# A change to a kernel

A Trainium2 kernel in raw Bass. Each change is traced through the code before it is run; then its result is given, and at the end why.

## The inputs

From the reference program:

~~~python
kernel_name = 'mk_flamingo_gated_d1_seqx_r2_539c44'
~~~

The reference program's inputs, by name, type and shape:

~~~text
x: float32 [16, 256, 2048]
ctx_4096: float32 [16, 256, 2048]
g_xattn: float32 [1]
g_ffn: float32 [1]
L0_xattn_Wq: float32 [256, 256]
L0_xattn_bq: float32 [256]
L0_xattn_Wk: float32 [256, 256]
L0_xattn_bk: float32 [256]
L0_xattn_Wv: float32 [256, 256]
L0_xattn_bv: float32 [256]
L0_xattn_Wo: float32 [256, 256]
L0_xattn_bo: float32 [256]
L0_ffn_router_weight: float32 [64, 2048]
L0_ffn_router_bias: float32 [64]
L0_ffn_expert_bias: float32 [64, 2048]
~~~

## The kernel

This version passes the check below. Parts that the changes do not touch are left out, as marked.

~~~python
from contextlib import ExitStack
import concourse.bass as bass
from concourse import mybir
F32 = mybir.dt.float32
F32R = mybir.dt.float32r
BF16 = mybir.dt.bfloat16
F16 = mybir.dt.float16
I32 = mybir.dt.int32
ALU = mybir.AluOpType
ACT = mybir.ActivationFunctionType
AX = mybir.AxisListType.X
P = 128
SUB = 32
HPG = 4
WINDOW = 16
LEFT = WINDOW // 2
KEYS = 48
CHUNK = 512
NB = CHUNK // SUB
HALF = NB // 2
UNITS = 4
EPS = 1e-5
# ... lines 23 to 30 stand in the diff
    G = C // P
    NCH = T // CHUNK
    N = B * NCH
    E = wrT.shape[1]
    TB = CHUNK // P
    HD = C // 8
    SCALE = float(HD) ** -0.5
    assert HD == SUB and G == 2 and NCH == 4 and HPG * HD == P and B % 2 == 0
    with ExitStack() as stack:
        def sb(name, shape, dt=F32):
            return stack.enter_context(nc.sbuf_tensor(name, shape, dt))
        def bank(name):
            return stack.enter_context(nc.psum_tensor(name, [P, 512], F32))
        def sem(name):
            return stack.enter_context(nc.semaphore(name))
        x_in = sb("x_in", [P, G, T])
        x_hi = sb("x_hi", [P, G, CHUNK], F32R)
        x_lo = sb("x_lo", [P, G, CHUNK], F32R)
        c_in = sb("c_in", [P, G, CHUNK])
        c_hi = sb("c_hi", [P, G, CHUNK], F32R)
        c_lo = sb("c_lo", [P, G, CHUNK], F32R)
        x_res = sb("x_res", [P, G, CHUNK])
        wq_raw = sb("wq_raw", [P, G, C])
        w_hi = {k: sb(f"w{k}_hi", [P, G, C], F32R) for k in "qkvo"}
# ... lines 55 to 68 stand in the diff
        att_hi = sb("att_hi", [P, G, CHUNK], F32R)
# ... lines 70 to 76 stand in the diff
        ident_b = sb("ident_b", [P, P], BF16)
        mask = sb("mask", [P, HALF, KEYS], BF16)
        wr_sum = sb("wr_sum", [P, E])
        rb = sb("rb", [P, E])
# ... lines 81 to 83 left out
        st_in = sb("st_in", [P, G, NCH, 6])
        st_x1 = sb("st_x1", [P, G, NCH, 6])
# ... lines 86 to 88 left out
        rs_in = sb("rs_in", [P, G])
        rs_x1 = sb("rs_x1", [P, G])
        nt = sb("nt", [P, G])
        pad = sb("pad", [P, 6])
        pool_pad = sb("pool_pad", [P, 1])
        neg_mean_in = sb("neg_mean_in", [P, G])
        neg_mean_x1 = sb("neg_mean_x1", [P, G])
        neg_max = sb("neg_max", [P, UNITS, HALF])
        p_sum = sb("p_sum", [P, UNITS, HALF])
        p_inv = sb("p_inv", [P, UNITS, HALF])
        lg = sb("lg", [P, G, 2, E])
# ... lines 100 to 105 left out
        wd = sb("wd", [P, G, E + 1])
        wd_t = sb("wd_t", [E + 1, G, P])
        ps_s = [bank(f"ps_s{i}") for i in range(2)]
        ps_a = [bank(f"ps_a{i}") for i in range(G)]
        ps_j = [bank(f"ps_j{i}") for i in range(2)]
        ps_t = bank("ps_t")
        ps_r = bank("ps_r")
        ctx_in = sem("ctx_in")
        x_ld = [sem(f"x_ld{i}") for i in range(NCH)]
        res_in = sem("res_in")
        out_st = [sem(f"out_st{i}") for i in range(G)]
        w_ld = sem("w_ld")
        r_ld = sem("r_ld")
        consts = sem("consts")
        zeros = sem("zeros")
        w_high = sem("w_high")
        w_low = sem("w_low")
# ... lines 123 to 125 left out
        av_mm = sem("av_mm")
# ... lines 127 to 129 left out
        v_mm = sem("v_mm")
# ... lines 131 to 134 left out
        mix_mm = sem("mix_mm")
        xh_rdy = sem("xh_rdy")
# ... lines 137 to 147 stand in the diff
        wt_rdy = sem("wt_rdy")
        wqh_rdy = sem("wqh_rdy")
# ... lines 150 to 158 stand in the diff
        su_rdy = sem("su_rdy")
        iv_rdy = sem("iv_rdy")
# ... lines 161 to 179 left out
        def done(per, b, c, off, i):
            return b * (per * NCH) + (per * (c + off) + i + 1)
        def live(b, c, off):
            return not isinstance(b, int) or 0 <= NCH * b + c + off < N
# ... lines 184 to 187 left out
        def seq(b):
            return not isinstance(b, int) or 0 <= b < B
        def need(eng, s, value):
            if not isinstance(value, int) or value > 0:
                eng.wait_ge(s, value)
        def walk(eng, step):
# ... lines 194 to 198 left out
            with eng.Fori(2, B - 3, 2) as b:
                for c in range(NCH):
                    step(b, c, 0)
                for c in range(NCH):
                    step(b + 1, c, 1)
            for b in range(B - 2, B + 1):
                for c in range(NCH):
                    step(b, c, b % 2)
        def place(c, off):
            return (c + off) % NCH, (c + off) // NCH
        def cols(ch):
            return slice(ch * CHUNK, (ch + 1) * CHUNK)
        def part(words, k):
# ... lines 212 to 239 stand in the diff
                        need(sp, x1_rdy[g], done(1, b, c, -1, 0))
                    sp.dma_start(x_res[:], rows_in).then_inc(res_in, 16)
                if live(b, c, 3) and live(b, c, 2):
                    ch, db = place(c, 3)
                    rows_in = address(ctx[b + db, :, cols(ch)].rearrange("(g p) t -> p g t", g=G))
                    need(sp, cl_rdy, done(1, b, c, 2, 0))
                    sp.dma_start(c_in[:], rows_in).then_inc(ctx_in, 16)
                if live(b, c, 5) and live(b, c, 1):
                    ch, db = place(c, 5)
                    rows_in = address(x[b + db, :, cols(ch)].rearrange("(g p) t -> p g t", g=G))
                    need(sp, xl_rdy, done(1, b, c, 1, 0))
                    sp.dma_start(x_in[:, :, cols(ch)], rows_in).then_inc(x_ld[ch], 16)
                if finishing(b, c):
# ... lines 253 to 255 left out
                    sp.dma_start(rows_out, x1[1 - par][:, g, :]).then_inc(out_st[g], 16)
            walk(sp, step)
            for g in range(G):
                sp.wait_ge(out_st[g], 16 * (B + 1))
            sp.wait_ge(w_ld, 16 * 10)
            sp.wait_ge(r_ld, 16 * 3)
        @block.gpsimd
        def _(pool):
            pool.memset(ident[:], 0.0).then_inc(consts, 1)
            pool.memset(ident_b[:], 0.0).then_inc(consts, 1)
            pool.memset(mask[:], 0.0).then_inc(consts, 1)
            pool.wait_ge(consts, 3)
            pool.affine_select(out=ident[:], in_=ident[:], compare_op=ALU.not_equal, fill=1.0, base=0,
                               pattern=[[-1, P]], channel_multiplier=1).then_inc(consts, 1)
            pool.affine_select(out=ident_b[:], in_=ident_b[:], compare_op=ALU.not_equal, fill=1.0, base=0,
                               pattern=[[-1, P]], channel_multiplier=1).then_inc(consts, 1)
            pool.wait_ge(consts, 5)
            for h in range(HPG):
                m = mask[SUB * h:SUB * (h + 1)]
                pool.affine_select(out=m, in_=m, compare_op=ALU.is_ge, fill=NEG, base=0,
                                   pattern=[[0, HALF], [1, KEYS]], channel_multiplier=-1).then_inc(consts, 1)
                pool.wait_ge(consts, 6 + 2 * h)
# ... lines 278 to 289 stand in the diff
            def inverse_root(chain, base, mv, rs, neg_mean, ready):
                k = [0]
                def link(ins):
                    k[0] += 1
                    ins.then_inc(chain, 1)
                    pool.wait_ge(chain, base + k[0])
                    pool.tensor_tensor(pool_pad[:], ident[:, 0:1], ident[:, 0:1], ALU.mult)
                link(pool.tensor_scalar(half_var[:], mv[:, :, 1], EPS, None, ALU.add))
                link(pool.tensor_scalar(rs[:].bitcast(I32), half_var[:].bitcast(I32), -0.5, float(RSQRT_SEED),
                                       ALU.mult, ALU.add))
# ... lines 300 to 306 left out
                pool.tensor_scalar(neg_mean[:], mv[:, :, 0], -1.0, None, ALU.mult).then_inc(ready, 1)
# ... lines 308 to 311 left out
            def step(b, c, par):
# ... lines 313 to 316 left out
                def x_low():
                    ch, _ = place(c, 1)
                    need(pool, xh_rdy, done(1, b, c, 1, 0))
                    pool.tensor_tensor(x_lo[:], x_in[:, :, cols(ch)], x_hi[:], ALU.subtract).then_inc(xl_rdy, 1)
                if live(b, c, 2):
                    need(pool, ch_rdy, done(1, b, c, 2, 0))
                    pool.tensor_tensor(c_lo[:], c_in[:], c_hi[:], ALU.subtract).then_inc(cl_rdy, 1)
                if live(b, c, 1) and c < 3:
                    x_low()
                if live(b, c, -1):
                    pch, db = place(c, -1)
                    rows = x1[(par if db == 0 else 1 - par)][:, 1, cols(pch)]
                    need(pool, ob_rdy, done(1, b, c, -1, 0))
                    need(pool, res_in, done(1, b, c, -1, 0) * 16)
                    pool.tensor_tensor(rows, rows, x_res[:, 1], ALU.add).then_inc(x1_rdy[1], 1)
                def normalise(u):
                    need(pool, iv_rdy, done(UNITS, b, c, 0, u))
                    pool.tensor_tensor(score[:, u], score[:, u],
                                       p_inv[:, u, :].unsqueeze(2).to_broadcast([P, HALF, KEYS]),
                                       ALU.mult).then_inc(pm_rdy, 1)
                def low(u):
# ... lines 338 to 343 stand in the diff
                    low(0)
                    low(1)
                if live(b, c, 1) and c == 3:
                    x_low()
                if live(b, c, 0):
# ... lines 349 to 354 stand in the diff
                    pool.tensor_tensor(pool_pad[:], ident[:, 0:1], ident[:, 0:1], ALU.mult)
                    inverse_root(root2, (b - 1) * NEWTON, mv_x1, rs_x1, neg_mean_x1, ln2_rdy)
            walk(pool, step)
        @block.scalar
        def _(act):
            act.wait_ge(w_ld, 16 * 10)
# ... lines 361 to 377 stand in the diff
                    for h in range(HPG):
                        r = slice(SUB * h, SUB * (h + 1))
                        act.activation(q_diag[r, g, :, r], ps_s[g][r, :].rearrange("p (n i) -> p n i", i=SUB),
                                       ACT.Identity, bias=bias["q"][r, g:g + 1]).then_inc(q_rdy, 1)
# ... lines 382 to 391 left out
                def centre():
                    ch, db = place(c, 1)
                    need(act, x_ld[ch], (b + db + 1) * 16)
                    need(act, ln1_rdy, b + db + 1)
                    for g in range(G):
                        act.activation(x_in[:, g, cols(ch)], x_in[:, g, cols(ch)], ACT.Identity,
                                       bias=neg_mean_in[:, g:g + 1]).then_inc(xc_rdy, 1)
                def x_high():
                    ch, _ = place(c, 1)
                    need(act, xc_rdy, done(2, b, c, 1, 1))
                    need(act, q_mm, done(2, b, c, 0, 1))
                    act.activation(x_hi[:], x_in[:, :, cols(ch)], ACT.Copy).then_inc(xh_rdy, 1)
                def exponent(u):
                    need(act, sh_rdy, done(UNITS, b, c, 0, u))
                    act.activation(score[:, u], score[:, u], ACT.Exp, scale=SCALE).then_inc(e_rdy, 1)
                def high(u):
# ... lines 408 to 419 stand in the diff
                    need(act, ctx_in, done(1, b, c, 2, 0) * 16)
# ... lines 421 to 426 stand in the diff
                    exponent(1)
                def output_bias():
                    ch, db = place(c, -1)
                    buf = x1[(par if db == 0 else 1 - par)]
# ... lines 431 to 433 left out
                    act.activation(buf[:, 1, cols(ch)], ps_j[1][:], ACT.Identity,
                                   bias=bias["o"][:, 1:2]).then_inc(ob_rdy, 1)
# ... lines 436 to 442 left out
                if c == 2 and seq(b - 1):
                    need(act, wt_mm, b)
                    act.activation(wd_t[:], ps_t[0:E + 1, 0:G * P].rearrange("e (g p) -> e g p", g=G),
                                   ACT.Copy).then_inc(wt_rdy, 1)
                def copy_rows(g):
                    need(act, t_mm, done(2, b, c, -1, g))
                    need(act, r_mm, done(1, b, c, -2, 0))
# ... lines 450 to 460 stand in the diff
                    act.activation(keys[:, g, at], ps_j[g][:], ACT.Identity,
                                   bias=bias["k"][:, g:g + 1]).then_inc(k_rdy, 1)
                if live(b, c, 0):
                    exponent(2)
                    high(0)
                    exponent(3)
# ... lines 467 to 477 stand in the diff
                        for j in range(2):
                            act.activation(lg[:, g, j], lg[:, g, j], ACT.Exp, bias=neg_top[:, g:g + 1],
                                           accum_out=z_all[:, g, j:j + 1]).then_inc(le_rdy, 1)
                if c == 3 and seq(b + 1):
                    need(act, ln1_rdy, b + 2)
                    need(act, q_mm, done(2, b, c, 0, 1))
                    for g in range(G):
                        act.activation(w_hi["q"][:, g], wq_raw[:, g], ACT.Copy, scale=rs_in[:, g:g + 1]).then_inc(wqh_rdy, 1)
# ... lines 486 to 497 left out
        def _(dve):
            dve.memset(q_diag[:], 0.0).then_inc(zeros, 1)
# ... lines 500 to 516 stand in the diff
                need(dve, st1_rdy, b * (NCH * G) + NCH * G)
# ... lines 518 to 523 stand in the diff
                    stats_in(g, ch)
            aggregate_in(0)
            ROUTER = 12
# ... lines 527 to 546 stand in the diff
                    need(dve, s_mm, done(UNITS, b, c, 0, u))
                    dve.tensor_reduce(neg_max[:, u], scores_of(u), AX, ALU.max, negate=True).then_inc(mx_rdy, 1)
                def shift(u):
                    need(dve, mx_rdy, done(UNITS, b, c, 0, u))
                    need(dve, pl_rdy, done(UNITS, b, c, 0, u - SCORE_SLOTS))
                    dve.tensor_tensor(score[:, u], scores_of(u), neg_max[:, u, :].unsqueeze(2).to_broadcast([P, HALF, KEYS]),
                                      ALU.add).then_inc(sh_rdy, 1)
                def total(u):
                    need(dve, e_rdy, done(UNITS, b, c, 0, u))
                    dve.tensor_reduce(p_sum[:, u], score[:, u], AX, ALU.add).then_inc(su_rdy, 1)
                def invert(u):
                    need(dve, su_rdy, done(UNITS, b, c, 0, u))
                    dve.reciprocal(p_inv[:, u], p_sum[:, u]).then_inc(iv_rdy, 1)
# ... lines 560 to 564 left out
                def residual():
                    g = 0
                    ch, db = place(c, -1)
# ... lines 568 to 572 left out
                    dve.scalar_tensor_tensor(buf[:, g, cols(ch)], ps_j[g][:], bias["o"][:, g:g + 1], x_res[:, g],
                                             ALU.add, ALU.add).then_inc(x1_rdy[0], 1)
                def stats_x1(g):
                    ch, db = place(c, -1)
                    buf = x1[(par if db == 0 else 1 - par)]
                    need(dve, x1_rdy[g], done(1, b, c, -1, 0))
                    dve.bn_stats(st_x1[:, g, ch], buf[:, g, cols(ch)]).then_inc(st2_rdy, 1)
                def finish(j):
                    g, buf = c - 2, x1[1 - par]
# ... lines 582 to 623 stand in the diff
                    attention_low(1)
                if stats and c == 3:
                    aggregate_in(b + 1)
                if now:
                    largest(0)
                    shift(0)
# ... lines 630 to 640 stand in the diff
                    total(0)
                    largest(2)
# ... lines 643 to 665 stand in the diff
                    for g in range(G):
                        dve.bn_aggr(mv_x1[:, g], st_x1[:, g]).then_inc(aggr2, 1)
# ... lines 668 to 679 stand in the diff
                    finish(1)
                if c == 3 and seq(b + 1):
                    need(dve, wqh_rdy, (b + 2) * G)
# ... lines 683 to 693 stand in the diff
                        finish(k)
                for k in (0, 1):
                    if now:
# ... lines 697 to 699 left out
            def router_logits(b, stage):
                base = (b - 1) * ROUTER
                if stage == 0:
                    need(dve, r_mm, (b - 1) * NCH + NCH)
                    need(dve, ln2_rdy, b)
                    for g in range(G):
                        dve.scalar_tensor_tensor(wd[:, g, 0:E], wr_sum[:], neg_mean_x1[:, g:g + 1],
                                                 ps_r[:, g * E:(g + 1) * E], ALU.mult, ALU.add).then_inc(small, 1)
                if stage == 1:
                    dve.wait_ge(small, base + 2)
                    for g in range(G):
                        dve.scalar_tensor_tensor(lg[:, g, 0], wd[:, g, 0:E], rs_x1[:, g:g + 1], rb[:],
                                                 ALU.mult, ALU.add).then_inc(small, 1)
# ... lines 713 to 722 left out
            def router_weights(b, stage):
                base = (b - 1) * ROUTER
# ... lines 725 to 729 left out
                if stage == 1:
                    dve.wait_ge(small, base + 10)
                    dve.tensor_scalar(z_inv[:], z_inv[:], gate_f[:], None, ALU.mult).then_inc(small, 1)
                if stage == 2:
                    dve.wait_ge(small, base + 11)
                    dve.tensor_tensor(wd[:, :, 0:E], wd[:, :, 0:E], z_inv[:].unsqueeze(2).to_broadcast([P, G, E]),
                                      ALU.mult).then_inc(small, 1)
                if stage == 3:
                    dve.wait_ge(small, base + 12)
                    dve.tensor_reduce(w_sum[:], wd[:, :, 0:E], AX, ALU.add).then_inc(wsum_rdy, 1)
                if stage == 4:
                    need(dve, wsum_rdy, 3 * b - 2)
                    dve.tensor_tensor(w_sum[:], w_sum[:], rs_x1[:], ALU.mult).then_inc(wsum_rdy, 1)
                if stage == 5:
                    need(dve, wsum_rdy, 3 * b - 1)
                    dve.tensor_scalar(row_a[:], w_sum[:], 1.0, None, ALU.add).then_inc(wsum_rdy, 1)
                    dve.tensor_tensor(wd[:, :, E:E + 1].rearrange("p g o -> p (g o)"), w_sum[:], neg_mean_x1[:],
                                      ALU.mult).then_inc(wd_rdy, 1)
            walk(dve, step)
# ... lines 749 to 755 stand in the diff
                n = 0
                for w, v in terms:
                    for i in range(G):
                        ins = pe.matmul(dst[:], w[:, i, o], v[:, i], start=(n == 0), stop=(n == 2 * G + 1))
                        n += 1
                return ins
            def step(b, c, par):
                def mixture(j):
# ... lines 764 to 772 left out
                    pe.matmul(ps_a[j % 2][:], wd_t[:, g], ex[:, cols(j)], start=True, stop=True).then_inc(mix_mm, 1)
                def scores(u):
# ... lines 775 to 782 left out
                    for n in range(HALF):
                        tb = half * HALF + n
                        at = c * CHUNK + tb * SUB
                        ins = pe.matmul(s[:, n * KEYS:(n + 1) * KEYS], q_diag[:, g, tb], keys[:, g, at:at + KEYS],
                                        start=False, stop=(n == HALF - 1))
                    ins.then_inc(s_mm, 1)
                def output(g):
# ... lines 790 to 792 left out
                        need(pe, k_rdy, done(2, b, c, 1, g))
# ... lines 794 to 812 stand in the diff
                def queries():
# ... lines 814 to 835 left out
                if c == 2 and seq(b - 1):
                    need(pe, wd_rdy, b)
                    need(pe, xt_rdy, done(2, b, c, -2, 1) if live(b, c, -2) else 2 * N)
# ... lines 839 to 847 stand in the diff
                        need(pe, wt_rdy, b)
                    for k in range(TB):
                        t = ch * CHUNK + k * P
                        ins = pe.transpose(ps_t[:, k * P:(k + 1) * P], buf[:, g, t:t + P], ident[:])
                    ins.then_inc(t_mm, 1)
# ... lines 853 to 856 left out
                if live(b, c, -2):
                    ch, db = place(c, -2)
                    need(pe, xt_rdy, done(2, b, c, -2, 1))
                    if ch == 0:
                        need(pe, lg_rdy, b * G)
                        if isinstance(b, int) and b == 0:
                            need(pe, sum_rdy, 2)
                    for k in range(TB):
                        for g in range(G):
                            ins = pe.matmul(ps_r[:, g * E:(g + 1) * E], x1_t[:, g, k], wr[:, ch * TB + k],
                                            start=(ch == 0 and k == 0 and g == 0),
                                            stop=(ch == NCH - 1 and k == TB - 1), skip_group_check=True)
                    ins.then_inc(r_mm, 1)
# ... lines 870 to 875 stand in the diff
                            need(pe, ob_rdy if g else x1_rdy[0], done(1, b, c, -1, 0))
                        else:
                            need(pe, k_rdy, done(2, b, c, 1, g))
                        project(ps_j[g], "v", g, c_hi, c_lo).then_inc(v_mm, 1)
                if live(b, c, -1):
                    rows(1)
                if finishing(b, c):
                    mixture(0)
# ... lines 884 to 890 stand in the diff
                    mixture(3)
# ... lines 892 to 898 stand in the diff
    import numpy as np
# ... lines 900 to 903 left out
    col = lambda v: np.ascontiguousarray(v.reshape(2, 128).T)
    arrays = {
        "x_dram": a["x"], "ctx_dram": a["ctx_4096"], "g_xattn_dram": a["g_xattn"], "g_ffn_dram": a["g_ffn"],
        "wqT_dram": a["L0_xattn_Wq"].T, "bq_dram": col(a["L0_xattn_bq"]),
# ... lines 908 to 920 left out
~~~

## The check

Each version is built for the chip and then run in the instruction-level simulator with its race detector on. The run must end, and the outputs must be finite and agree with the reference within bounds. A version can fail by a data race, a semaphore race, a deadlock, NaN or inf, wrong values, a read of memory that it has not written, or a refusal by the build. The simulator fills memory that was never written with NaN and refuses most reads of bytes that still belong to an earlier tile.

## Change 1, to the kernel above

~~~diff
--- before.py
+++ after.py
@@ -23,8 +23,9 @@
 NEG = -1e30
 RSQRT_SEED = 0x5F3759DF
 SCORE_SLOTS = 4
-TOP = 2.0 ** 14
-TINY = 1e-30
+TOP = 2.0 ** 15
+BLKS = NB + 1
+WIN = CHUNK + SUB
 def gated_window_attention_and_router(nc, x, ctx, g_xattn, g_ffn, wqT, bq, wkT, bk, wvT, bv, woT, bo,
                                       wrT, rbias, experts, out):
     B, C, T = x.shape
@@ -55,14 +56,21 @@
         w_lo = {k: sb(f"w{k}_lo", [P, G, C], F32R) for k in "qkvo"}
         bias = {k: sb(f"b{k}_col", [P, G]) for k in "qkvo"}
         keys = sb("keys", [P, G, LEFT + T + LEFT])
-        values = sb("values", [P, G, LEFT + T + SUB - LEFT])
         q_diag = sb("q_diag", [P, G, NB, P])
-        v_pair = sb("v_pair", [P, G, CHUNK + SUB])
-        v_diag = sb("v_diag", [P, G, NB + 1, P])
-        v_max = sb("v_max", [P, G, NCH])
-        v_top = sb("v_top", [P, G])
-        v_unscale = sb("v_unscale", [P, 2, G])
-        v_scale = sb("v_scale", [P, G])
+        v_win = [sb(f"v_win{i}", [P, G, WIN]) for i in range(2)]
+        v_turn = sb("v_turn", [P, G, WIN])
+        v_diag = sb("v_diag", [P, G, P * BLKS])
+        wv_raw = sb("wv_raw", [P, G, C])
+        c_sq = sb("c_sq", [P, G, CHUNK])
+        sq = sb("sq", [P, 2, NCH])
+        w_sq = sb("w_sq", [P, 2])
+        w_norm = sb("w_norm", [P, 2])
+        c_sum = sb("c_sum", [P, 1])
+        v_root = sb("v_root", [P, 1])
+        v_scale = [sb(f"v_scale{i}", [P, 1]) for i in range(2)]
+        v_unscale = [sb(f"v_unscale{i}", [P, 1]) for i in range(2)]
+        v_bias = [sb(f"v_bias{i}", [P, G]) for i in range(2)]
+        all_ones = sb("all_ones", [P, P])
         score = sb("score", [P, SCORE_SLOTS, HALF, KEYS])
         prob = sb("prob", [P, 2, HALF, 2 * SUB])
         prob_t = sb("prob_t", [P, G, NB * 2 * SUB])
@@ -70,7 +78,6 @@
         att_lo = sb("att_lo", [P, G, CHUNK], F32R)
         x1 = [sb(f"x1_{i}", [P, G, T]) for i in range(2)]
         x1_t = sb("x1_t", [P, G, TB, P])
-        ones = x1_t[:, 0, 0, :]
         wr = sb("wr", [P, T // P, E])
         ex = sb("ex", [E + 1, T])
         ident = sb("ident", [P, P])
@@ -137,11 +144,25 @@
         ch_rdy = sem("ch_rdy")
         xc_rdy = sem("xc_rdy")
         vh_rdy = sem("vh_rdy")
+        sq_ld = sem("sq_ld")
+        sq0_ld = sem("sq0_ld")
+        sq_rdy = sem("sq_rdy")
+        sq_mm = sem("sq_mm")
+        wsq_mm = sem("wsq_mm")
+        wn_rdy = sem("wn_rdy")
+        wsq_rdy = sem("wsq_rdy")
+        sc_step = sem("sc_step")
+        sc_rdy = sem("sc_rdy")
+        wvh_rdy = sem("wvh_rdy")
+        wvl_rdy = sem("wvl_rdy")
+        halo_r = sem("halo_r")
+        halo_l = sem("halo_l")
+        vt_rdy = sem("vt_rdy")
+        vd_ld = [sem(f"vd_ld{g}") for g in range(G)]
         ph_rdy = sem("ph_rdy")
         ah_rdy = sem("ah_rdy")
         e_rdy = sem("e_rdy")
         q_rdy = sem("q_rdy")
-        v_rdy = sem("v_rdy")
         k_rdy = sem("k_rdy")
         xt_rdy = sem("xt_rdy")
         le_rdy = sem("le_rdy")
@@ -150,9 +171,6 @@
         ob_rdy = sem("ob_rdy")
         xl_rdy = sem("xl_rdy")
         al_rdy = sem("al_rdy")
-        vd_rdy = sem("vd_rdy")
-        vm_rdy = sem("vm_rdy")
-        vs_rdy = sem("vs_rdy")
         vl_rdy = sem("vl_rdy")
         mx_rdy = sem("mx_rdy")
         sh_rdy = sem("sh_rdy")
@@ -212,28 +230,48 @@
             v = words.bitcast(F16)
             axes = " ".join(f"a{i}" for i in range(len(v.shape) - 1))
             return v.rearrange(f"{axes} (n k) -> {axes} n k", k=2)[..., k]
+        def diag_part(words, g, j, k):
+            return words[:, g].bitcast(F16).rearrange("p (m j k) -> p j k m", j=BLKS, k=2)[:, j, k]
         block = stack.enter_context(nc.Block())
         @block.sync
         def _(sp):
             sp.dma_start(c_in[:], ctx[0, :, cols(0)].rearrange("(g p) t -> p g t", g=G)).then_inc(ctx_in, 16)
-            for i, w in enumerate((wkT, wvT, woT)):
+            for i, w in enumerate((wkT, woT)):
                 sp.dma_start(x1[1][:, :, i * C:(i + 1) * C], w.rearrange("(g p) o -> p g o", g=G)).then_inc(w_ld, 16)
+            sp.dma_start(wv_raw[:], wvT.rearrange("(g p) o -> p g o", g=G)).then_inc(w_ld, 16)
             sp.dma_start(wq_raw[:], wqT.rearrange("(g p) o -> p g o", g=G)).then_inc(w_ld, 16)
             for k, v in zip("qkvo", (bq, bk, bv, bo)):
                 sp.dma_start(bias[k][:], v).then_inc(w_ld, 16)
             sp.dma_start(gates[:, 0:1], g_xattn.partition_broadcast(P)).then_inc(w_ld, 16)
             sp.dma_start(gates[:, 1:2], g_ffn.partition_broadcast(P)).then_inc(w_ld, 16)
+            sp.dma_start(x1[0][:], ctx[0].rearrange("(g p) t -> p g t", g=G)).then_inc(sq0_ld, 16)
             for ch in range(NCH):
                 sp.dma_start(x_in[:, :, cols(ch)],
                              x[0, :, cols(ch)].rearrange("(g p) t -> p g t", g=G)).then_inc(x_ld[ch], 16)
+            sp.dma_start(c_sq[:], ctx[1, :, cols(0)].rearrange("(g p) t -> p g t", g=G)).then_inc(sq_ld, 16)
             sp.dma_start(rb[:], rbias.partition_broadcast(P)).then_inc(r_ld, 16)
             sp.dma_start(wr[:], wrT.rearrange("(n p) e -> p n e", p=P)).then_inc(r_ld, 16)
             sp.dma_start(ex[0:E, :], experts).then_inc(r_ld, 16)
+            sp.wait_ge(sq_rdy, NCH + 1)
+            sp.dma_start(c_sq[:], ctx[1, :, cols(1)].rearrange("(g p) t -> p g t", g=G)).then_inc(sq_ld, 16)
             def address(ap):
                 if not isinstance(ap.offset, int):
                     sp.to_reg(ap.offset * 4)
                 return ap
             def step(b, c, par):
+                if live(b, c, 0):
+                    need(sp, vt_rdy, done(G, b, c, 0, G - 1))
+                    for g in range(G):
+                        need(sp, av_mm, done(2, b, c, -1, g))
+                        for h in range(HPG):
+                            r = slice(SUB * h, SUB * (h + 1))
+                            sp.dma_start(v_diag[r, g, SUB * h * BLKS:SUB * (h + 1) * BLKS],
+                                         v_turn[r, g]).then_inc(vd_ld[g], 16)
+                if live(b, c, 8) and live(b, c, 2):
+                    ch, db = place(c, 8)
+                    rows_in = address(ctx[b + db, :, cols(ch)].rearrange("(g p) t -> p g t", g=G))
+                    need(sp, sq_rdy, done(1, b, c, 7, 0))
+                    sp.dma_start(c_sq[:], rows_in).then_inc(sq_ld, 16)
                 if live(b, c, 0):
                     rows_in = address(x[b, :, cols(c)].rearrange("(g p) t -> p g t", g=G))
                     for g in range(G):
@@ -278,12 +316,11 @@
                 pool.affine_select(out=m, in_=m, compare_op=ALU.is_ge, fill=NEG, base=WINDOW - 1,
                                    pattern=[[0, HALF], [-1, KEYS]], channel_multiplier=1).then_inc(consts, 1)
                 pool.wait_ge(consts, 7 + 2 * h)
-            pool.memset(ones, 1.0).then_inc(consts, 1)
-            for rows in (keys, values):
-                pool.memset(rows[:, :, 0:LEFT], 0.0).then_inc(zeros, 1)
-                pool.memset(rows[:, :, LEFT + T:], 0.0).then_inc(zeros, 1)
+            pool.memset(all_ones[:], 1.0).then_inc(consts, 1)
+            pool.memset(keys[:, :, 0:LEFT], 0.0).then_inc(zeros, 1)
+            pool.memset(keys[:, :, LEFT + T:], 0.0).then_inc(zeros, 1)
             pool.memset(prob[:], 0.0).then_inc(zeros, 1)
-            pool.wait_ge(zeros, 7)
+            pool.wait_ge(zeros, 5)
             pool.memset(ex[E:E + 1, :], 1.0).then_inc(consts, 1)
             pool.wait_ge(consts, 15)
             NEWTON = 15
@@ -338,6 +375,21 @@
                     need(pool, ph_rdy, done(UNITS, b, c, 0, u))
                     pool.tensor_tensor(part(prob[:, u % 2], 1)[:, :, 0:KEYS], score[:, u],
                                        part(prob[:, u % 2], 0)[:, :, 0:KEYS], ALU.subtract).then_inc(pl_rdy, 1)
+                def halo_right():
+                    rows = v_win[(c + 1) % 2][:, :, LEFT + CHUNK:]
+                    if c == 2:
+                        need(pool, vl_rdy, done(2, b, c, 1, 1))
+                        pool.memset(rows, 0.0).then_inc(halo_r, 1)
+                    else:
+                        need(pool, vl_rdy, done(2, b, c, 2, 1))
+                        pool.tensor_copy(rows, v_win[c % 2][:, :, LEFT:SUB]).then_inc(halo_r, 1)
+                def halo_left():
+                    rows = v_win[c % 2][:, :, 0:LEFT]
+                    need(pool, vl_rdy, done(2, b, c, 2, 1))
+                    if c == 2:
+                        pool.memset(rows, 0.0).then_inc(halo_l, 1)
+                    else:
+                        pool.tensor_copy(rows, v_win[(c + 1) % 2][:, :, CHUNK:CHUNK + LEFT]).then_inc(halo_l, 1)
                 if live(b, c, 0):
                     normalise(0)
                     normalise(1)
@@ -349,6 +401,11 @@
                     normalise(2)
                     normalise(3)
                     low(2)
+                if live(b, c, 1):
+                    halo_right()
+                if live(b, c, 2):
+                    halo_left()
+                if live(b, c, 0):
                     low(3)
                 if c == 0 and seq(b - 1):
                     need(pool, aggr2, b * (G + 1))
@@ -361,17 +418,29 @@
             act.activation(gate_a[:], gates[:, 0:1], ACT.Tanh).then_inc(gate_rdy, 1)
             act.activation(gate_f[:], gates[:, 1:2], ACT.Tanh).then_inc(gate_rdy, 1)
             act.wait_ge(gate_rdy, 3)
-            for i, k in enumerate("kvo"):
+            for i, k in enumerate("ko"):
                 act.activation(w_hi[k][:], x1[1][:, :, i * C:(i + 1) * C], ACT.Copy,
                                ).then_inc(w_high, 1)
-            act.wait_ge(zeros, 7)
+            act.activation(v_turn[:, :, 0:C], wv_raw[:], ACT.Square, accum_out=w_sq[:, 0:1]).then_inc(wsq_rdy, 1)
+            act.activation(x1_t[:, 0, 0, 0:G], bias["v"][:], ACT.Square, accum_out=w_sq[:, 1:2]).then_inc(wsq_rdy, 1)
+            act.wait_ge(sq0_ld, 16)
+            for ch in range(NCH):
+                rows = x1[0][:, :, cols(ch)]
+                act.activation(rows, rows, ACT.Square, accum_out=sq[:, 0, ch:ch + 1]).then_inc(sq_rdy, 1)
+            act.wait_ge(sq_ld, 16)
+            act.activation(c_sq[:], c_sq[:], ACT.Square, accum_out=sq[:, 1, 0:1]).then_inc(sq_rdy, 1)
+            act.wait_ge(zeros, 5)
+            def scale_values(b, q):
+                need(act, sc_rdy, b + 1)
+                act.activation(w_hi["v"][:], wv_raw[:], ACT.Copy, scale=v_scale[q][:]).then_inc(wvh_rdy, 1)
+            scale_values(0, 0)
             def step(b, c, par):
                 def attention_high(g):
                     need(act, av_mm, done(2, b, c, -1, g))
                     need(act, o_mm, done(2, b, c, -2, 1))
                     need(act, al_rdy, done(2, b, c, -2, g))
                     act.activation(att_hi[:, g], ps_a[g][:], ACT.Copy,
-                                   scale=v_unscale[:, (c - 1) % 2, g:g + 1]).then_inc(ah_rdy, 1)
+                                   scale=v_unscale[par if c else 1 - par][:]).then_inc(ah_rdy, 1)
                 def spread_queries(g):
                     need(act, q_mm, done(2, b, c, 0, g))
                     need(act, s_mm, done(UNITS, b, c, -1, UNITS - 1))
@@ -408,12 +477,9 @@
                     need(act, pm_rdy, done(UNITS, b, c, 0, u))
                     need(act, pt_rdy, done(UNITS, b, c, 0, u - 2))
                     act.activation(part(prob[:, u % 2], 0)[:, :, 0:KEYS], score[:, u], ACT.Copy).then_inc(ph_rdy, 1)
-                if live(b, c, 0):
-                    for g in range(G):
-                        if g == 0:
-                            need(act, vs_rdy, done(3, b, c, 0, 2))
-                        act.activation(part(v_pair[:, g], 0), values[:, g, c * CHUNK:(c + 1) * CHUNK + SUB],
-                                       ACT.Copy, scale=v_scale[:, g:g + 1]).then_inc(vh_rdy, 1)
+                if c == 2 and seq(b + 1) and live(b, c, 0):
+                    need(act, v_mm, done(2, b, c, 1, 1))
+                    scale_values(b + 1, 1 - par)
                 if live(b, c, 0):
                     exponent(0)
                 if live(b, c, 2):
@@ -421,6 +487,13 @@
                     need(act, k_mm, done(2, b, c, 1, 1))
                     need(act, cl_rdy, done(1, b, c, 1, 0))
                     act.activation(c_hi[:], c_in[:], ACT.Copy).then_inc(ch_rdy, 1)
+                if live(b, c, 7):
+                    need(act, sq_ld, done(1, b, c, 7, 0) * 16 - 64)
+                    if c == 1:
+                        need(act, sq_mm, b + 2)
+                    act.activation(c_sq[:], c_sq[:], ACT.Square,
+                                   accum_out=sq[:, (1 - par if c == 0 else par), (c + 3) % NCH:(c + 3) % NCH + 1]
+                                   ).then_inc(sq_rdy, 1)
                 if live(b, c, 1) and c < 3:
                     centre()
                 if live(b, c, 0):
@@ -450,11 +523,13 @@
                     act.activation(x1_t[:, g], ps_t[:].rearrange("p (k t) -> p k t", k=TB), ACT.Copy).then_inc(xt_rdy, 1)
                 ch, _ = place(c, 2)
                 at = slice(LEFT + ch * CHUNK, LEFT + (ch + 1) * CHUNK)
-                def copy_values(g):
+                def values_high(g):
+                    q = par if c < 2 else 1 - par
                     need(act, v_mm, done(2, b, c, 2, g))
-                    need(act, vl_rdy, done(2, b, c, -1, 1))
-                    act.activation(values[:, g, at], ps_j[g][:], ACT.Identity,
-                                   bias=bias["v"][:, g:g + 1]).then_inc(v_rdy, 1)
+                    need(act, vt_rdy, done(G, b, c, 0, g))
+                    need(act, halo_l, done(1, b, c, 1, 0))
+                    act.activation(part(v_win[c % 2][:, g, LEFT:LEFT + CHUNK], 0), ps_j[g][:], ACT.Identity,
+                                   bias=v_bias[q][:, g:g + 1]).then_inc(vh_rdy, 1)
                 def copy_keys(g):
                     need(act, k_mm, done(2, b, c, 2, g))
                     need(act, s_mm, done(UNITS, b, c, -1, UNITS - 1))
@@ -467,11 +542,11 @@
                 if live(b, c, -1):
                     copy_rows(0)
                 if live(b, c, 2):
-                    copy_values(0)
+                    values_high(0)
                 if live(b, c, 0):
                     high(1)
                 if live(b, c, 2):
-                    copy_values(1)
+                    values_high(1)
                 if c == 1 and seq(b - 1):
                     need(act, lg_rdy, b * G)
                     for g in range(G):
@@ -500,17 +575,17 @@
             dve.memset(v_diag[:], 0.0).then_inc(zeros, 1)
             dve.wait_ge(gate_rdy, 2)
             dve.wait_ge(w_ld, 16 * 10)
-            wo_staged = x1[1][:, :, 2 * C:3 * C]
+            wo_staged = x1[1][:, :, C:2 * C]
             dve.tensor_scalar(wo_staged, wo_staged, gate_a[:], None, ALU.mult).then_inc(gate_rdy, 1)
             dve.tensor_scalar(bias["o"][:], bias["o"][:], gate_a[:], None, ALU.mult).then_inc(sum_rdy, 1)
-            for i, k in enumerate("kvo"):
+            for i, k in enumerate("ko"):
                 dve.wait_ge(w_high, i + 1)
                 dve.tensor_tensor(w_lo[k][:], x1[1][:, :, i * C:(i + 1) * C], w_hi[k][:], ALU.subtract).then_inc(w_low, 1)
             dve.memset(pad[:, 3:4], 0.0).then_inc(fin_rdy, NCH * G)
             for g in range(G):
                 dve.memset(pad[:, 4 + g:5 + g], 0.0).then_inc(out_st[g], 16)
             dve.wait_ge(sum_rdy, 1)
-            dve.wait_ge(zeros, 7)
+            dve.wait_ge(zeros, 5)
             def stats_in(g, ch):
                 dve.bn_stats(st_in[:, g, ch], x_in[:, g, cols(ch)]).then_inc(st1_rdy, 1)
             def aggregate_in(b):
@@ -518,6 +593,37 @@
                 dve.memset(pad[:, 1:2], 0.0).then_inc(aggr1, 1)
                 for g in range(G):
                     dve.bn_aggr(mv_in[:, g], st_in[:, g]).then_inc(aggr1, 1)
+            SCALES = 4
+            def scales(b, q, stage):
+                base = b * SCALES
+                if stage == 0:
+                    need(dve, sq_mm, b + 1)
+                    dve.tensor_reduce(c_sum[:], ps_t[:, 0:NCH], AX, ALU.add).then_inc(sc_step, 1)
+                if stage == 1:
+                    need(dve, sc_step, base + 1)
+                    dve.tensor_scalar(v_root[:], c_sum[:], w_norm[:, 0:1], w_norm[:, 1:2],
+                                      ALU.mult, ALU.add).then_inc(sc_step, 1)
+                if stage == 2:
+                    need(dve, sc_step, base + 2)
+                    dve.tensor_scalar(v_root[:].bitcast(I32), v_root[:].bitcast(I32), -0.5, float(RSQRT_SEED),
+                                      ALU.mult, ALU.add).then_inc(sc_step, 1)
+                if stage == 3:
+                    need(dve, sc_step, base + 3)
+                    dve.tensor_scalar(v_scale[q][:], v_root[:], TOP, None, ALU.mult).then_inc(sc_step, 1)
+                if stage == 4:
+                    need(dve, sc_step, base + 4)
+                    dve.reciprocal(v_unscale[q][:], v_scale[q][:])
+                    dve.tensor_scalar(v_bias[q][:], bias["v"][:], v_scale[q][:], None, ALU.mult).then_inc(sc_rdy, 1)
+            def values_weight_low(b, q):
+                need(dve, wvh_rdy, b + 1)
+                dve.scalar_tensor_tensor(w_lo["v"][:], wv_raw[:], v_scale[q][:], w_hi["v"][:],
+                                         ALU.mult, ALU.subtract).then_inc(wvl_rdy, 1)
+            dve.wait_ge(wsq_mm, 1)
+            dve.tensor_copy(w_norm[:], ps_t[:, NCH:NCH + 2]).then_inc(wn_rdy, 1)
+            dve.wait_ge(wn_rdy, 1)
+            for stage in range(SCALES + 1):
+                scales(0, 0, stage)
+            values_weight_low(0, 0)
             for ch in range(NCH):
                 dve.wait_ge(x_ld[ch], 16)
                 for g in range(G):
@@ -527,20 +633,21 @@
             def step(b, c, par):
                 def attention_low(g):
                     need(dve, ah_rdy, done(2, b, c, -1, g))
-                    dve.scalar_tensor_tensor(att_lo[:, g], ps_a[g][:], v_unscale[:, (c - 1) % 2, g:g + 1],
+                    dve.scalar_tensor_tensor(att_lo[:, g], ps_a[g][:], v_unscale[par if c else 1 - par][:],
                                              att_hi[:, g], ALU.mult, ALU.subtract).then_inc(al_rdy, 1)
                 def values_low(g):
-                    need(dve, vh_rdy, done(2, b, c, 0, g))
-                    dve.scalar_tensor_tensor(part(v_pair[:, g], 1), values[:, g, c * CHUNK:(c + 1) * CHUNK + SUB],
-                                             v_scale[:, g:g + 1], part(v_pair[:, g], 0),
-                                             ALU.mult, ALU.subtract).then_inc(vl_rdy, 1)
-                def spread(g, heads):
-                    need(dve, vl_rdy, done(2, b, c, 0, g))
-                    need(dve, av_mm, done(2, b, c, -1, g))
-                    for h in heads:
-                        r = slice(SUB * h, SUB * (h + 1))
-                        dve.transpose(v_diag[r, g, :, r],
-                                      v_pair[r, g].rearrange("p (n i) -> p n i", i=SUB)).then_inc(vd_rdy, 1)
+                    q = par if c < 2 else 1 - par
+                    rows = v_win[c % 2][:, g, LEFT:LEFT + CHUNK]
+                    need(dve, vh_rdy, done(2, b, c, 2, g))
+                    dve.scalar_tensor_tensor(part(rows, 1), ps_j[g][:], v_bias[q][:, g:g + 1], part(rows, 0),
+                                             ALU.add, ALU.subtract).then_inc(vl_rdy, 1)
+                def values_turn(g):
+                    if g == 0:
+                        need(dve, halo_r, done(1, b, c, 0, 0))
+                        need(dve, halo_l, done(1, b, c, 0, 0))
+                    need(dve, vd_ld[g], done(1, b, c, -1, 0) * (16 * HPG))
+                    dve.transpose(v_turn[:, g].rearrange("p (d j) -> p j d", j=BLKS),
+                                  v_win[c % 2][:, g].rearrange("p (j i) -> p j i", i=SUB)).then_inc(vt_rdy, 1)
                 def scores_of(u):
                     return ps_s[u % 2][:, 0:HALF * KEYS].rearrange("p (n k) -> p n k", k=KEYS)
                 def largest(u):
@@ -582,42 +689,18 @@
                     need(dve, mix_mm, (b - 1) * (NCH * G) + NCH * g + j + 1)
                     dve.scalar_tensor_tensor(buf[:, g, cols(j)], buf[:, g, cols(j)], row_a[:, g:g + 1],
                                              ps_a[j % 2][:], ALU.mult, ALU.add).then_inc(fin_rdy, 1)
-                def values_largest():
-                    ch, _ = place(c, 2)
-                    need(dve, v_rdy, done(2, b, c, 2, 1))
-                    dve.tensor_reduce(v_max[:, :, ch], values[:, :, LEFT + ch * CHUNK:LEFT + (ch + 1) * CHUNK],
-                                      AX, ALU.max, apply_absolute_value=True).then_inc(vm_rdy, 1)
-                def values_scale(stage):
-                    ch = c
-                    first, last = max(ch - 1, 0), min(ch + 1, NCH - 1)
-                    slot = v_unscale[:, ch % 2]
-                    if stage == 0:
-                        need(dve, vm_rdy, done(1, b, c, 1 if live(b, c, 1) else 0, 0))
-                        dve.tensor_reduce(v_top[:], v_max[:, :, first:last + 1], AX, ALU.max).then_inc(vs_rdy, 1)
-                    if stage == 1:
-                        need(dve, vs_rdy, done(3, b, c, 0, 0))
-                        dve.tensor_scalar(slot, v_top[:], TINY, 1.0 / TOP, ALU.max, ALU.mult).then_inc(vs_rdy, 1)
-                    if stage == 2:
-                        need(dve, vs_rdy, done(3, b, c, 0, 1))
-                        dve.reciprocal(v_scale[:], slot).then_inc(vs_rdy, 1)
                 if isinstance(b, int) and b == 0 and c == 0:
                     dve.wait_ge(sum_mm, 1)
                     dve.tensor_copy(wr_sum[:], ps_r[:, 0:E]).then_inc(sum_rdy, 1)
                 if isinstance(b, int) and b == 0 and c == 1:
                     dve.wait_ge(sum_rdy, 2)
                 now, before, stats = live(b, c, 0), live(b, c, -1), live(b, c, 4) and live(b, c, 0)
-                if now:
-                    values_scale(0)
                 if stats:
                     ch, db = place(c, 4)
                     need(dve, x_ld[ch], (b + db + 1) * 16)
                     stats_in(0, ch)
-                if now:
-                    values_scale(1)
                 if before:
                     attention_low(0)
-                if now:
-                    values_scale(2)
                 if stats:
                     stats_in(1, ch)
                 if before:
@@ -630,11 +713,10 @@
                 if before:
                     residual()
                 if now:
-                    values_low(0)
                     largest(1)
-                    spread(0, (0,))
+                    values_turn(0)
                     shift(1)
-                    spread(0, (1, 2, 3))
+                    values_turn(1)
                 if before:
                     stats_x1(0)
                 if now:
@@ -643,23 +725,36 @@
                     invert(0)
                     shift(2)
                 routing = c == 1 and seq(b - 1)
+                scaling = c == 1 and seq(b + 1) and now
+                if scaling:
+                    scales(b + 1, 1 - par, 0)
                 if now:
                     total(1)
+                if scaling:
+                    scales(b + 1, 1 - par, 1)
                 if routing:
                     router_logits(b, 0)
                 if now:
                     largest(3)
                 if routing:
                     router_logits(b, 1)
+                if scaling:
+                    scales(b + 1, 1 - par, 2)
                 if now:
                     invert(1)
                     shift(3)
+                if scaling:
+                    scales(b + 1, 1 - par, 3)
                 if routing:
                     router_logits(b, 2)
                 if now:
                     total(2)
+                if scaling:
+                    scales(b + 1, 1 - par, 4)
                 if before:
                     stats_x1(1)
+                if c == 2 and seq(b + 1) and now:
+                    values_weight_low(b + 1, 1 - par)
                 if c == 0 and seq(b - 1):
                     need(dve, st2_rdy, b * (NCH * G))
                     dve.memset(pad[:, 2:3], 0.0).then_inc(aggr2, 1)
@@ -668,12 +763,16 @@
                 if routing:
                     router_logits(b, 3)
                 if now:
-                    values_low(1)
                     invert(2)
                     total(3)
+                if live(b, c, 2):
+                    values_low(0)
+                if now:
+                    invert(3)
                     turn(0)
-                    invert(3)
-                    spread(1, (0,))
+                if live(b, c, 2):
+                    values_low(1)
+                if now:
                     turn(1)
                 if finishing(b, c):
                     finish(0)
@@ -683,11 +782,7 @@
                     for g in range(G):
                         dve.scalar_tensor_tensor(w_lo["q"][:, g], wq_raw[:, g], rs_in[:, g:g + 1], w_hi["q"][:, g],
                                                  ALU.mult, ALU.subtract).then_inc(wql_rdy, 1)
-                if live(b, c, 2):
-                    values_largest()
                 for k in range(HPG):
-                    if now and k:
-                        spread(1, (k,))
                     if routing:
                         router_weights(b, k)
                     if finishing(b, c) and k >= 2:
@@ -749,7 +844,11 @@
         @block.tensor
         def _(pe):
             pe.wait_ge(consts, 15)
-            pe.wait_ge(w_low, 3)
+            pe.wait_ge(wsq_rdy, 2)
+            pe.matmul(ps_t[:, NCH:NCH + 2], all_ones[:], w_sq[:], start=True, stop=True).then_inc(wsq_mm, 1)
+            pe.wait_ge(sq_rdy, NCH)
+            pe.matmul(ps_t[:, 0:NCH], all_ones[:], sq[:, 0], start=True, stop=True).then_inc(sq_mm, 1)
+            pe.wait_ge(w_low, 2)
             def project(dst, k, g, hi, lo):
                 o = slice(g * P, (g + 1) * P)
                 terms = [(w_hi[k], hi), (w_lo[k], hi), (w_hi[k], lo)]
@@ -794,19 +893,19 @@
                     project(ps_j[g], "o", g, att_hi, att_lo).then_inc(o_mm, 1)
                 def attend(g):
                     need(pe, pt_rdy, done(UNITS, b, c, -1, 2 * g + 1))
-                    need(pe, vd_rdy, done(8, b, c, -1, 4 * g + 3))
+                    need(pe, vd_ld[g], done(1, b, c, -1, 0) * (16 * HPG))
                     need(pe, al_rdy, done(2, b, c, -2, g))
                     if c == 3 and seq(b - 1):
                         need(pe, fin_rdy, final(b - 1, 0, 2 + g))
                     if c == 0 and seq(b - 2):
                         need(pe, fin_rdy, final(b - 2, 1, 2 + g))
-                    for j in range(NB + 1):
+                    for j in range(BLKS):
                         lo = max(0, (2 * j - 1) * SUB)
                         hi = min(2 * NB * SUB, (2 * j + 1) * SUB)
                         q0 = max(0, (j - 1) * SUB)
                         q1 = min(CHUNK, (j + 1) * SUB)
                         for n, (kv, kp) in enumerate(((0, 0), (1, 0), (0, 1))):
-                            ins = pe.matmul(ps_a[g][:, q0:q1], part(v_diag[:, g, j], kv),
+                            ins = pe.matmul(ps_a[g][:, q0:q1], diag_part(v_diag, g, j, kv),
                                             part(prob_t[:, g, lo:hi], kp),
                                             start=(j == 0 and n == 0), stop=(j == NB), skip_group_check=True)
                     ins.then_inc(av_mm, 1)
@@ -839,9 +938,15 @@
                     for g in range(G):
                         ins = pe.transpose(ps_t[0:E + 1, g * P:(g + 1) * P], wd[:, g], ident[:])
                     ins.then_inc(wt_mm, 1)
+                if c == 1 and seq(b + 1) and live(b, c, 0):
+                    need(pe, sq_rdy, done(1, b, c, 6, 0))
+                    need(pe, xt_rdy, done(2, b, c, -2, 1))
+                    pe.matmul(ps_t[:, 0:NCH], all_ones[:], sq[:, 1 - par], start=True, stop=True).then_inc(sq_mm, 1)
                 def rows(g):
                     ch, db = place(c, -1)
                     buf = x1[(par if db == 0 else 1 - par)]
+                    if c == 1 and seq(b + 1) and g == 0:
+                        need(pe, sc_step, (b + 1) * 4 + 1)
                     need(pe, x1_rdy[g], done(1, b, c, -1, 0))
                     need(pe, xt_rdy, done(2, b, c, -1, g - 1))
                     if c == 2 and seq(b - 1):
@@ -870,6 +975,8 @@
                 if live(b, c, -1):
                     rows(0)
                 if live(b, c, 2):
+                    if c == 2:
+                        need(pe, wvl_rdy, b + 2)
                     for g in range(G):
                         need(pe, cl_rdy, done(1, b, c, 2, 0))
                         if live(b, c, -1):
@@ -884,7 +991,7 @@
                     mixture(1)
                 if live(b, c, 2):
                     for g in range(G):
-                        need(pe, v_rdy, done(2, b, c, 2, g))
+                        need(pe, vl_rdy, done(2, b, c, 2, g))
                         project(ps_j[g], "k", g, c_hi, c_lo).then_inc(k_mm, 1)
                 if finishing(b, c):
                     mixture(2)
@@ -892,7 +999,7 @@
                 if isinstance(b, int) and b == -1 and c == 3:
                     pe.wait_ge(r_ld, 16 * 3)
                     for k in range(T // P):
-                        ins = pe.matmul(ps_r[:, 0:E], ones, wr[:, k], start=(k == 0), stop=(k == T // P - 1))
+                        ins = pe.matmul(ps_r[:, 0:E], all_ones[:], wr[:, k], start=(k == 0), stop=(k == T // P - 1))
                     ins.then_inc(sum_mm, 1)
             walk(pe, step)
 def kernel(**inputs):
~~~

### Trace

1. Hunks, in order.
- Constants: `TOP` becomes 2^15; `BLKS`=17, `WIN`=544. T=2048, C=256.
- SBUF: `values`, `v_pair`, `v_max` go. `v_win[2]`, `v_turn`, a flat `v_diag` [P,2,2176], `wv_raw`, `c_sq`, `all_ones` and small scale tiles come.
- Semaphores: `sq_*`, `wsq_*`, `wn_rdy`, `sc_*`, `wv*_rdy`, `halo_r`, `halo_l`, `vt_rdy`, `vd_ld[g]` come; `v_rdy`, `vd_rdy`, `vm_rdy`, `vs_rdy` go.
- SP: loads `wv_raw`, `x1[0]`, `c_sq`; per step 8 DMAs `v_turn` to `v_diag`.
- Pool: `zeros` target 7 to 5; halo copies.
- ACT: Square with `accum_out`, `scale_values`, `values_high`.
- DVE: `scales`, `values_weight_low`, `values_low`, `values_turn`.
- PE: sum matmuls into `ps_t[:, 0:6]`, `diag_part`, new waits.

2. Space, per partition. Removed: `values` 2×2080×4 = 16640, `v_pair` 4352. Added: `v_win` 8704, `v_turn` 4352, `wv_raw` 2048, `c_sq` 4096, `all_ones` 512, together 19712 plus small tiles. `v_diag` stays 17408 bytes. The total shrinks by about 1 KiB.

3. Constants. `w_ld`: 2+1+1+4+2 = 10 DMAs, 160 as waited. `zeros`: three Pool memsets and two DVE memsets, 5. `consts`: 5+8+1+1 = 15. `w_high`, `w_low`: 2 each. All agree.

4. `sq_rdy` and `sq_ld`. With N_c = 4b+c, `done(1,b,c,off,0)` = N_c+off+1. The prologue squares chunks 0..4 (`sq_rdy` 5). The prologue loads chunk 4 (`sq_ld` 16), and chunk 5 (32) after `sq_rdy>=5`. The SP step loads chunk N_c+8 from N_c=-2, so chunk 6 first, after `sq_rdy >= N_c+8` = 6. ACT squares chunk N_c+7 when `live(b,c,7)`, with `sq_ld >= (N_c+8)*16-64`. At N_c=-2 that is 32, chunk 5 landed. That fits only if ACT's first such step is N_c=-2; at b=-1, c=0 the condition is also live (chunk 3, wait 0) and at c=1 (chunk 4, wait 16). The first trips of `walk` are in lines 194 to 198, left out. The `c_in` load guarded by `live(3) and live(2)`, and `c_hi` first at N_c=-2, suit a start at b=-1, c=2. On that start the counts match. One `c_sq` load is in flight at a time, since each waits on the previous square.

5. Slot of `sq`. Chunk N_c+7: for c=0 it is batch b+1, ch 3, slot `1-par`; for c≥1 it is batch b+2, slot `par`, ch c-1. At b=-1, c=2, par=1: slot 1, ch 1, chunk 5, correct. Overwrite of slot `par` at c=1 waits `sq_mm >= b+2`; PE's matmul at (b,1) raises it to b+2 after `sq_rdy >= 4b+8`, which is chunk 4b+7, squared at (b,0). No cycle. At b=0 the earlier reader of slot 0 is the prologue matmul, covered by in-order completion.

6. Prologue on `ps_t`. PE: the `wsq_mm` matmul writes columns 4:6 of `ps_t`, then `pe.wait_ge(sq_rdy, NCH)`, then a matmul writes columns 0:4 of the same bank, all 128 partitions. DVE: `dve.wait_ge(wsq_mm, 1)` then `tensor_copy(w_norm[:], ps_t[:, NCH:NCH + 2]).then_inc(wn_rdy, 1)`. Is the DVE read ordered with the second matmul? The only printed wait on `wn_rdy` is DVE's own. PE's wait `sq_rdy>=4` comes from ACT's Squares, which wait on `sq0_ld` only. ACT waited earlier on `w_ld` and `gate_rdy>=3`; that third increment is DVE's `wo_staged` scaling, which precedes the copy. In the other direction DVE waits only on `wsq_mm` 1, not `sq_mm`, before the copy. So a DVE read and a PE write of bank `ps_t` have no order. The Trainium skill, page PSUM — Partial Sum Buffer, states that two engines on one bank and quadrant collide even at disjoint columns, and that guarding goes by bank and not by address. Both can be active at once: DVE reaches the copy after two weight subtractions and waits on `zeros`, while ACT runs four Squares of 1024 elements. This is an unordered pair on one bank.

7. Prologue reuse of SBUF. ACT's Square writes `v_turn[:, :, 0:C]` as scratch; DVE's first `values_turn` follows `wsq_mm`, hence `wsq_rdy`, so it is ordered. The scratch `x1_t[:, 0, 0, 0:G]` is later rewritten by ACT after many waits. `x1[0]` squared in place is rewritten at N_c=1, after DVE saw `sq_mm`. `bias["v"]`, `wv_raw` follow `w_ld` 160. These close.

8. `ps_t` in the loop, step (b,1). The sum matmul waits `xt_rdy >= done(2,b,c,-2,1)`, the last `copy_rows` of the previous step. `rows(0)` waits `sc_step >= 4(b+1)+1`, which is stage 0 of `scales(b+1)`. Cycle test: DVE reaches stage 0 after `shift(2)`, needing `s_mm` for unit 2, and `stats_x1(0)`. The place of `scores(2)` relative to `rows(0)` on PE lies in lines left out; `scores(2)` needs only earlier DVE work, and a hang would need it after `rows(0)`. That stays open.

9. Halos. Chunk k lives in `v_win[k%2]`, written at step k-2. `values_high` waits `vt_rdy >= done(G,b,c,0,g)`, so chunk N_c has been transposed for that g first. `halo_left` writes `v_win[c%2][:, :, 0:8]` for both g after `vl_rdy` of g=1, which DVE raises after both turns. `halo_right` for chunk N_c+1 writes columns 520:544 (24) from columns 8:32 (24), shapes equal. Boundary: chunk N_c+1 is last when c=2, and chunk N_c+2 is first when c=2; both memset. Counts: `halo_r` first at N_c=-1, `halo_l` first at N_c=-2; the turn at N_c=0 needs 1 of each. At c=2 `halo_right` waits on `vl_rdy` of step N_c-1, after turn N_c-1, the last reader of columns 520:544 of that buffer. The next `values_high` into `v_win[c%2]` is two steps on and waits `halo_l` N_c+2 and a `vt_rdy` that follows `halo_r`. Closed.

10. Unscale signal. Stage 4 issues `reciprocal(v_unscale[q])` with no increment, then a `tensor_scalar` raising `sc_rdy`. ACT reads `v_unscale` steps later and after many DVE-raised waits; whether the detector credits a later same-queue increment the Trainium skill does not say. A lesser possible race.

11. `v_diag`. Eight DMAs per step, 4×16 = 64 on each `vd_ld[g]`; waits are whole multiples of 64. The next four wait on `av_mm` for the previous chunk, which needs PE's `vd_ld` wait, and on `vt_rdy`, which follows DVE's wait. No mixed counts. Layout: `v_turn` index d×17+j lands at (32h+d)×17+j, matching `(m j k)`; 544 words each side. The stationary step is 34 elements. Off-diagonal parts keep the memset zeros.

12. Values. The bound squared is ‖Wv‖²·‖ctx‖²+‖b‖² over a whole batch, loose by about a thousand or more, so scaled values sit near 10 to 30, well inside f16 with hi and lo parts. The seed root errs by a few percent, and `v_unscale` is its exact reciprocal. No overflow.

13. Weighing. First in time and unordered on every schedule is step 6: DVE's read of `ps_t[:, 4:6]` against PE's write of `ps_t[:, 0:4]`, in the prologue, with `wn_rdy` never waited on by PE. The bytes are disjoint, so the failure rests on the bank rule being checked. Below it rank the silent `reciprocal`, the open cycle of step 8, and a build refusal of the strided transpose or the f16 operand. The forecast is a data race on bank `ps_t`.

Verdict before the run: it fails with a data race (chance of passing: 27 in 100).

### Result

The version failed with a data race.

~~~text
PsumBankConflict: PSUM bank conflict (core 0): PE WRITE(ps_t) and the earlier DVE READ(ps_t) both use PSUM bank 6, partitions 0-31, and nothing orders them: the earlier instruction is DVE instruction #10 and engine PE is only synchronized with DVE instructions through #3.
Prior Instruction I-4431 : DVE TensorCopy wait:S[wsq_mm]>=1 out=[dt.float32@w_norm_set:[[2, 128], [1, 2]]] in=[dt.float32@ps_t_set+4:[[512, 128], [1, 2]]]  update:S[wn_rdy]++1
Current Instruction I-6876 :  PE Matmult wait:S[sq_rdy]>=4 out=[dt.float32@ps_t_set:[[512, 128], [1, 4]]] in=[dt.float32@sq_set:[[8, 128], [1, 4]], dt.float32@all_ones_set:[[128, 128], [1, 128]]] start_tensor_calc=True stop_tensor_calc=True tile_size=(128, 128) tile_position=(0, 0)  update:S[sq_mm]++1
~~~

## Trying a fix

Step 6 already found this fault. DVE instruction #10, I-4431, reads `ps_t[:, NCH:NCH + 2]` and raises `wn_rdy`; PE's I-6876 waits only for `sq_rdy` 4 before writing columns 0:4 of the same bank 6. The repair must make PE wait for `wn_rdy` 1.

~~~diff
--- before.py
+++ after.py
@@ -848,4 +848,5 @@
             pe.matmul(ps_t[:, NCH:NCH + 2], all_ones[:], w_sq[:], start=True, stop=True).then_inc(wsq_mm, 1)
             pe.wait_ge(sq_rdy, NCH)
+            pe.wait_ge(wn_rdy, 1)
             pe.matmul(ps_t[:, 0:NCH], all_ones[:], sq[:, 0], start=True, stop=True).then_inc(sq_mm, 1)
             pe.wait_ge(w_low, 2)
~~~

The second matmul now follows the copy's completion. No cycle arises: the copy needs `wsq_mm` 1, raised earlier on PE, and its other waits need no later PE work. The loop's sum matmul is already fenced by `xt_rdy`, and `rows(0)` by `sc_step`. No space or count changes. The remaining risk is a hidden fault: the order of `scores(2)` and `rows(0)` rests on left-out lines, and the strided transpose and the float16 operand have not been run. Chance of passing: 66 in 100.

The patched version passed the check.

The run confirms the patched version, though not on a chip. The wait is a cure that orders the read before the write. "The repair must make PE wait" is too strong: DVE waiting for `sq_mm` 1 before the copy would also order the pair. "already fenced by `xt_rdy`" fails at b=0, c=1, where the count is 0; there the earlier `wvl_rdy` wait, at b=-1, c=2, orders DVE's prologue reads of `ps_t` before the loop's sum matmul. That this step runs is inferred, since the start of `walk` is left out.

## Why change 1 failed

The Trainium skill, page PSUM — Partial Sum Buffer, sets the rule: two engines must not use one bank and quadrant at once, even at disjoint columns. Before the change no printed prologue line used `ps_t`, so no printed prologue pair on that bank needed ordering.

On a chip, an overlap would raise `PSUM_COLLISION` and could give `w_norm` wrong values, by the same page; whether the timing overlaps there was not run.

The trace in hindsight. Step 6 decided it: it named both accesses and the missing PE wait on `wn_rdy`. One count in step 9 is wrong: the `values_high` two steps on waits for `halo_l` N_c+4, not N_c+2, counted from the step under discussion; the ordering it argues still holds.

Step 4 rested on the left-out start of `walk`, step 8 on the left-out place of `scores(2)`, and step 12's "near 10 to 30" was an estimate.

The patched version keeps those counts, the `sc_step` wait, the `reciprocal` without increment, the strided transpose and `diag_part`, and it passed. So the hang weighed in step 8, the race in step 10 and the build refusal in step 13 did not show in the check. The pass does not measure the value range of step 12.

To carry over. When a change packs two small results into different columns of one PSUM bank, check that each later matmul into that bank and quadrant is ordered before or after the other engine's read of the earlier columns, for instance after it by a wait on the semaphore which that read raises. Prologue code needs this check as much as the loop does.
